# A change to a kernel

A Trainium2 kernel in Tile for eight cores. Each change is traced through the code before it is run; then its result is given, and at the end why.

## The inputs

From the reference program:

~~~python
kernel_name = 'mk_xattn_seq_d2_seqx_r4_f786ad'
~~~

The reference program's inputs, by name, type and shape, before any split over the cores:

~~~text
x: bfloat16 [16, 112, 256]
ctx_768: bfloat16 [16, 375, 192]
L0_xattn_Wq1: bfloat16 [256, 1024]
L0_xattn_Wk1: bfloat16 [256, 1024]
L0_xattn_Wv1: bfloat16 [256, 1024]
L0_xattn_Wo1: bfloat16 [1024, 256]
L0_xattn_bo1: bfloat16 [256]
L0_xattn_Wq2: bfloat16 [256, 1024]
L0_xattn_Wk2: bfloat16 [192, 1024]
L0_xattn_Wv2: bfloat16 [192, 1024]
L0_xattn_Wo2: bfloat16 [1024, 256]
L0_xattn_bo2: bfloat16 [256]
L0_xattn_Wp: bfloat16 [256, 2048]
L0_xattn_bp: bfloat16 [2048]
L0_xattn_Wf: bfloat16 [1024, 256]
L0_xattn_bf: bfloat16 [256]
L0_xattn_g1: bfloat16 [256]
L0_xattn_b1: bfloat16 [256]
L0_xattn_g2: bfloat16 [256]
L0_xattn_b2: bfloat16 [256]
L0_xattn_g3: bfloat16 [256]
L0_xattn_b3: bfloat16 [256]
L1_xattn_Wq: bfloat16 [256, 256]
L1_xattn_bq: bfloat16 [256]
L1_xattn_Wk: bfloat16 [192, 256]
L1_xattn_bk: bfloat16 [256]
L1_xattn_Wv: bfloat16 [192, 256]
L1_xattn_bv: bfloat16 [256]
L1_xattn_Wo: bfloat16 [256, 256]
L1_xattn_bo: bfloat16 [256]
L1_xattn_ln_g: bfloat16 [256]
L1_xattn_ln_b: bfloat16 [256]
L1_xattn_W1: bfloat16 [256, 1024]
L1_xattn_b1: bfloat16 [1024]
L1_xattn_W2: bfloat16 [1024, 256]
L1_xattn_b2: bfloat16 [256]
~~~

## The kernel

This version passes the check below.

~~~python
import contextlib
from concourse import bass, mybir
from concourse.masks import make_identity
BF = mybir.dt.bfloat16
F32 = mybir.dt.float32
I32 = mybir.dt.int32
AF = mybir.ActivationFunctionType
OP = mybir.AluOpType
ACT = mybir.EngineType.Activation
POOL = mybir.EngineType.Pool
DVE = mybir.EngineType.DVE
PE = mybir.EngineType.PE
PSUM = bass.MemoryType.PSUM
NB = 2
T = 112
KT = 125
NH = 16
EPS = 1e-5
LO, HI = 1e-25, 1e25
def input_shard_spec():
    ax = ("core_a", "core_b", "hbm")
    return {"x": (ax, None, None), "ctx_768": (ax, None, None)}
def weave(*lists):
    items = []
    for n, l in enumerate(lists):
        for i, f in enumerate(l):
            items.append(((i + 0.5) / len(l), n, i, f))
    for it in sorted(items, key=lambda t: t[:3]):
        it[3]()
def run(*fs):
    for f in fs:
        if isinstance(f, (list, tuple)):
            run(*f)
        else:
            f()
def kernel(tc, ins, outs):
    nc = tc.nc
    out = outs[0]
    W = lambda l, n: ins["L%d_xattn_%s" % (l, n)]
    with contextlib.ExitStack() as es:
        wp = es.enter_context(tc.sbuf_pool(name="w", bufs=1))
        kp = es.enter_context(tc.sbuf_pool(name="work", bufs=2))
        psS = es.enter_context(tc.tile_pool(name="psS", bufs=2, space=PSUM))
        psV = es.enter_context(tc.tile_pool(name="psV", bufs=2, space=PSUM))
        psM = es.enter_context(tc.tile_pool(name="psM", bufs=2, space=PSUM))
        x_bf = wp.tile([T, NB, 256], BF, name="x_bf")
        nc.sync.dma_start(out=x_bf[:], in_=ins["x"].rearrange("b t f -> t b f"))
        ctx = wp.tile([KT, NB, 3, 192], BF, name="ctx")
        nc.sync.dma_start(out=ctx[:], in_=ins["ctx_768"].rearrange("b (k p) f -> p b k f", p=KT))
        rowsA = wp.tile([8, 128], BF, name="rowsA")
        for i, n in enumerate(("g1", "b1", "g2", "b2")):
            nc.sync.dma_start(out=rowsA[2 * i:2 * i + 2, :], in_=W(0, n).rearrange("(c p) -> c p", p=128))
        def loadw(l, n):
            w = W(l, n)
            kk, m = w.shape
            if kk == 192:
                t = wp.tile([128, 2, m], BF, name="w%d%s" % (l, n))
                for f in range(2):
                    nc.sync.dma_start(out=t[:, f, :], in_=w[64 * f:64 * f + 128, :])
                return t
            t = wp.tile([128, kk // 128, m], BF, name="w%d%s" % (l, n))
            nc.sync.dma_start(out=t[:], in_=w.rearrange("(k p) m -> p k m", p=128))
            return t
        wk2 = loadw(0, "Wk2")
        wq1 = loadw(0, "Wq1")
        wk1 = loadw(0, "Wk1")
        wv1 = loadw(0, "Wv1")
        wv2 = loadw(0, "Wv2")
        wo1 = loadw(0, "Wo1")
        wq2 = loadw(0, "Wq2")
        wo2 = loadw(0, "Wo2")
        lwk = loadw(1, "Wk")
        lwv = loadw(1, "Wv")
        wpp = loadw(0, "Wp")
        wf = loadw(0, "Wf")
        lwq = loadw(1, "Wq")
        lwo = loadw(1, "Wo")
        lw1 = loadw(1, "W1")
        lw2 = loadw(1, "W2")
        mhalf = wp.tile([128, 2], F32, name="mhalf")
        nc.vector.memset(mhalf[:], -0.5)
        warm = wp.tile([128, 2], F32, name="warm")
        nc.scalar.activation(warm[:], mhalf[:], AF.Exp)
        ident = wp.tile([128, 128], BF, name="ident")
        make_identity(nc, ident[:])
        mask = wp.tile([128, 2, T], BF, name="mask")
        iot = wp.tile([128, 1], I32, name="iot")
        nc.gpsimd.iota(iot[:], pattern=[[0, 1]], base=0, channel_multiplier=1)
        def make_mask():
            modd_i = wp.tile([128, 1], I32, name="modd_i")
            nc.vector.tensor_scalar(modd_i[:], iot[:], 4, 1, OP.logical_shift_right, OP.bitwise_and)
            modd = wp.tile([128, 1], F32, name="modd")
            nc.vector.tensor_copy(modd[:], modd_i[:])
            nc.vector.memset(mask[:], 1.0)
            nc.vector.tensor_scalar(mask[:, 1, :], mask[:, 1, :], modd[:], None, OP.mult)
            nc.vector.tensor_tensor(out=mask[:, 0, :], in0=mask[:, 0, :], in1=mask[:, 1, :], op=OP.subtract)
        later = [("bp", 0, 16), ("bq", 1, 2), ("bk", 1, 2), ("b1", 1, 8), ("g3", 0, 2), ("b3", 0, 2),
                 ("ln_g", 1, 2), ("ln_b", 1, 2), ("bv", 1, 2)]
        rows = wp.tile([128, 128], BF, name="rows")
        zer = wp.tile([128, 512], BF, name="zer")
        nc.vector.memset(zer[:].bitcast(F32), 0.0)
        nc.vector.memset(rows[:].bitcast(F32), 0.0)
        col = {("g1", 0): 0, ("b1", 0): 2, ("g2", 0): 4, ("b2", 0): 6}
        r = 0
        for n, l, c in later:
            col[(n, l)] = 8 + r
            r += c
        def load_rows():
            for n, l, c in later:
                r = col[(n, l)] - 8
                nc.gpsimd.dma_start(out=rows[r:r + c, :], in_=W(l, n).rearrange("(c p) -> c p", p=128))
        nrow = r
        vcol = wp.tile([128, 8 + nrow], F32, name="vcol")
        def vc(n, l, i):
            c = col[(n, l)] + i
            return vcol[:, c:c + 1]
        def vcolA():
            pt = psM.tile([128, 8], BF, name="mm")
            nc.tensor.transpose(pt[:], rowsA[:], ident[:8, :8])
            nc.vector.tensor_copy(vcol[:, 0:8], pt[:])
        def vcolB():
            pt = psM.tile([128, 128], BF, name="mm")
            nc.tensor.transpose(pt[:], rows[:], ident[:])
            nc.vector.tensor_copy(vcol[:, 8:8 + nrow], pt[:, 0:nrow])
        def bias_mm(ps, n, l, i, cnt, cols, start):
            c = col[(n, l)] + i - 8
            nc.tensor.matmul(ps, rows[:], ident[:, c:c + cnt].unsqueeze(2).broadcast_to([128, cnt, cols]), start=start, stop=False, skip_group_check=True)
        ctxT = wp.tile([128, 2, NB, 384], BF, name="ctxT")
        nc.vector.memset(ctxT[0:64, 1, :, :].rearrange("p b s -> p (b s)").bitcast(F32), 0.0)
        nc.vector.memset(ctxT[:, 0, :, 375:384], 0.0)
        nc.vector.memset(ctxT[64:128, 1, :, 375:384], 0.0)
        k1 = [wp.tile([128, 8, 128], BF, name="k1_%d" % b) for b in range(NB)]
        PB = [wp.tile([128, 3, NH, 128], BF, name="P%d" % b) for b in range(NB)]
        Vs1 = [wp.tile([T, NH, 65], BF, name="Vs1_%d" % b) for b in range(NB)]
        Vs2 = wp.tile([KT, NB, 3, NH, 65], BF, name="Vs2")
        Vs3 = wp.tile([KT, NB, 3, NH, 17], BF, name="Vs3")
        for b in range(NB):
            nc.vector.memset(k1[b][:, :, T:128], 0.0)
            nc.vector.memset(Vs1[b][:, :, 64:65], 1.0)
        for b in range(NB):
            nc.vector.memset(PB[b][:, 0, :, T:128], 0.0)
        for b in range(NB):
            nc.vector.memset(PB[b][:, 1:3, :, T:128].rearrange("p a b c -> p (a b) c"), 0.0)
        nc.vector.memset(Vs2[:, :, :, :, 64:65].rearrange("p a k b c -> p (a k b) c"), 1.0)
        nc.vector.memset(Vs3[:, :, :, :, 16:17].rearrange("p a k b c -> p (a k b) c"), 1.0)
        bc = {}
        def bcasts():
            for l, n in ((0, "bo1"), (0, "bo2"), (0, "bf"), (1, "bo"), (1, "b2")):
                t = wp.tile([T, 256], BF, name="bc%d%s" % (l, n))
                nc.gpsimd.dma_start(out=t[:], in_=W(l, n)[:].unsqueeze(0).broadcast_to([T, 256]))
                bc[(l, n)] = t
        def evac(o, i, eng):
            if eng == "v":
                nc.vector.tensor_copy(o, i)
            else:
                nc.scalar.copy(o, i)
        def ctx_T(b, f):
            pa = psM.tile([128, 3, 128], BF, name="mm")
            for k in range(3):
                nc.tensor.transpose(pa[:, k, :KT], ctx[:, b, k, f * 64:f * 64 + 128], ident[:KT, :KT])
            lo = 64 * f
            evac(ctxT[lo:, f, b, 0:375].rearrange("p (k t) -> p k t", k=3), pa[lo:, :, :KT], "av"[f])
        K2 = wp.tile([128, 8, NB, 384], BF, name="K2")
        K3 = wp.tile([128, 2, NB, 384], BF, name="K3")
        def k_proj2(m, eng):
            ps = psS.tile([128, 2, 512], F32, name="s")
            for f in range(2):
                for b in range(NB):
                    nc.tensor.matmul(ps[:, b, 0:384], wk2[:, f, m * 128:(m + 1) * 128], ctxT[:, f, b, :], start=(f == 0), stop=(f == 1))
            evac(K2[:, m, :, :], ps[:, :, 0:384], eng)
        def k_half2(b, m):
            ps = psM.tile([128, 384], F32, name="mm")
            for f in range(2):
                nc.tensor.matmul(ps[:], wk2[:, f, m * 128:(m + 1) * 128], ctxT[:, f, b, :], start=(f == 0), stop=(f == 1))
            evac(K2[:, m, b, :], ps[:], "v")
        def k_proj3(b, m):
            ps = psM.tile([128, 384], F32, name="mm")
            bias_mm(ps[:].unsqueeze(1), "bk", 1, m, 1, 384, True)
            for f in range(2):
                nc.tensor.matmul(ps[:], lwk[:, f, m * 128:(m + 1) * 128], ctxT[:, f, b, :], start=False, stop=(f == 1), skip_group_check=True)
            evac(K3[:, m, b, :], ps[:], "av"[b])
        def v_half2(b, k, n):
            ps = psM.tile([128, 512], F32, name="mm")
            for f in range(2):
                nc.tensor.matmul(ps[:], ctxT[:, f, b, k * KT:k * KT + 128], wv2[:, f, n * 512:(n + 1) * 512], start=(f == 0), stop=(f == 1))
            evac(Vs2[:, b, k, n * 8:n * 8 + 8, 0:64], ps[:KT, :].rearrange("p (h d) -> p h d", h=8), "v")
        def v_proj2(b, k, eng):
            ps = psS.tile([128, 2, 512], F32, name="s")
            for f in range(2):
                for n in range(2):
                    nc.tensor.matmul(ps[:, n, :], ctxT[:, f, b, k * KT:k * KT + 128], wv2[:, f, n * 512:(n + 1) * 512], start=(f == 0), stop=(f == 1))
            evac(Vs2[:, b, k, :, 0:64], ps[:KT, :, :].rearrange("p n (h d) -> p (n h) d", h=8), eng)
        def v_proj3(b, k, eng):
            ps = psV.tile([128, 256], F32, name="pv")
            for f in range(2):
                nc.tensor.matmul(ps[:], ctxT[:, f, b, k * KT:k * KT + 128], lwv[:, f, :], start=(f == 0), stop=(f == 1))
            evac(Vs3[:, b, k, :, 0:16], ps[:KT, :].rearrange("p (h d) -> p h d", h=NH), eng)
        rdens = wp.tile([T, 3, NB, NH], F32, name="rdens")
        fin = [wp.tile([T, 256], BF, name="fin%d" % b) for b in range(NB)]
        every = [wp.tile([T, 8, 256], BF, name="every%d" % b) for b in range(NB)]
        ones = wp.tile([T, 128], BF, name="ones")
        nc.vector.memset(ones[:], 1.0)
        cnt_i = wp.tile([1, 1], I32, name="cnt_i")
        NR = 3 * NB * NH
        ok = wp.tile([T, NR], BF, name="ok")
        okn = wp.tile([T, NH + 1], BF, name="okn")
        okb = wp.tile([T, 1], BF, name="okb")
        def in_range(dst, c0, c1):
            rd = rdens[:].rearrange("p l b h -> p (l b h)")[:, c0:c1]
            nc.vector.tensor_scalar(dst, rd, LO, None, OP.is_ge)
            nc.vector.scalar_tensor_tensor(dst, rd, HI, dst, OP.is_le, OP.mult)
        def check_dens0():
            in_range(ok[:, 0:NR - NH], 0, NR - NH)
            with nc.allow_low_precision("counts up to 96 are exact in bf16"):
                nc.vector.tensor_reduce(out=okn[:, NH:NH + 1], in_=ok[:, 0:NR - NH], op=OP.add, axis=mybir.AxisListType.X)
        def check_dens():
            in_range(okn[:, 0:NH], NR - NH, NR)
            with nc.allow_low_precision("counts up to 96 are exact in bf16"):
                nc.vector.tensor_reduce(out=okb[:], in_=okn[:], op=OP.add, axis=mybir.AxisListType.X)
            pc = psV.tile([128, 1], F32, name="pv")
            nc.tensor.matmul(pc[:], ones[:], okb[:], start=True, stop=True)
            nc.vector.tensor_copy(cnt_i[:], pc[0:1, :])
        def chain(b, kp, bt, guard=False):
            S = {}
            st = {}
            def ln_stat(src):
                s6 = kp.tile([T, 6], F32, name="st" + bt)
                mv = kp.tile([T, 2], F32, name="mv" + bt)
                rs = kp.tile([T, 1], F32, name="rs" + bt)
                nc.vector.bn_stats(s6[:], src)
                nc.vector.bn_aggr(mv[:], s6[:])
                nc.vector.tensor_scalar_add(mv[:, 1:2], mv[:, 1:2], EPS)
                nc.gpsimd.tensor_tensor(out=rs[:], in0=mv[:, 1:2], in1=mhalf[:T, 0:1], op=OP.pow)
                st["ln"] = (src, mv, rs)
            def ln_norm():
                src, mv, rs = st["ln"]
                st["xn"] = kp.tile([T, 256], BF, name="xn" + bt)
                nc.vector.tensor_scalar(st["xn"][:], src, mv[:, 0:1], rs[:], OP.subtract, OP.mult)
            def transp(xn, g=None, bb=None):
                pt = psM.tile([128, 2, T], BF, name="mm")
                dst = kp.tile([128, 2, T], BF, name="xT" + bt)
                for k in range(2):
                    nc.tensor.transpose(pt[:, k, :], xn[:, k * 128:(k + 1) * 128], ident[:T, :T])
                if g is None:
                    evac(dst[:], pt[:], "v")
                else:
                    for k in range(2):
                        nc.vector.tensor_scalar(dst[:, k, :], pt[:, k, :], vc(g[0], g[1], k), vc(bb[0], bb[1], k), OP.mult, OP.add)
                return dst
            def o_proj(OT, w, nk, res, dst):
                ps = psM.tile([T, 256], F32, name="mm")
                for k in range(nk):
                    st["mm"] = nc.tensor.matmul(ps[:], OT[:, k, :], w[:, k, :], start=(k == 0), stop=(k == nk - 1))
                nc.vector.tensor_tensor(out=dst, in0=ps[:], in1=res, op=OP.add)
                return ps
            def resb(src, bias, tag):
                t = kp.tile([T, 256], F32, name="rb" + tag + bt, bufs=1)
                nc.gpsimd.tensor_tensor(out=t[:], in0=src, in1=bias[:], op=OP.add)
                return t
            P = PB[b]
            def proj_step(w, dst, m, eng):
                def f():
                    ps = psM.tile([128, 4, T], F32, name="mm")
                    xT = st["xT"]
                    for j in range(4):
                        for k in range(2):
                            nc.tensor.matmul(ps[:, j, :], w[:, k, (m + j) * 128:(m + j + 1) * 128], xT[:, k, :], start=(k == 0), stop=(k == 1))
                    evac(dst()[:, m:m + 4, 0:T], ps[:], eng)
                return f
            def row_max(heads):
                mx = kp.tile([T, NH], F32, name="mx" + bt)
                for grp in heads:
                    ps = psS.tile([128, 2, 512], F32, name="s")
                    for h, j, l, r, pos in grp:
                        kw = {"tile_position": pos} if pos else {}
                        n = r.shape[1]
                        nc.tensor.matmul(ps[:T, j, 0:n], l, r, start=True, stop=True, **kw)
                    for h, j, l, r, pos in grp:
                        nc.vector.tensor_reduce(out=mx[:, h:h + 1], in_=ps[:T, j, 0:r.shape[1]], op=OP.max, axis=mybir.AxisListType.X)
                mneg = kp.tile([T, 128], BF, name="mneg" + bt)
                nc.vector.memset(mneg[:], 0.0)
                nc.vector.tensor_scalar(mneg[:, 0:NH], mx[:], -1.0, None, OP.mult)
                pt = psM.tile([128, T], BF, name="mm")
                nc.tensor.transpose(pt[:], mneg[:], ident[:T, :T])
                mT = kp.tile([128, T], BF, name="mT" + bt)
                nc.vector.tensor_copy(mT[:], pt[:])
                st["mT"] = mT
            def sub_max(o, h, stop):
                nc.tensor.matmul(o, ident[:, h:h + 1].broadcast_to([128, 128]), st["mT"][:], start=False, stop=stop, skip_group_check=True)
            def max64(kslice, nk, kt_n):
                def f():
                    kf = lambda m: K2[:, m, b, 0:KT * 3] if kt_n == 3 else k1[b][:, m, 0:T]
                    row_max([[(2 * m + j, j, st["q"][j * 64:(j + 1) * 64, m, :], kf(m)[j * 64:(j + 1) * 64, :], None) for j in range(2)]
                             for m in range(8)])
                return f
            def exp_steps(kslice, nk, kt_n):
                def step(k, hf):
                    def f():
                        qT = st["q"]
                        ps = psS.tile([128, 2, 512], F32, name="s")
                        for i in range(4):
                            m = hf * 4 + i
                            for j in range(2):
                                st["mm"] = nc.tensor.matmul(ps[:, j, i * T:(i + 1) * T], kslice(m, k)[j * 64:(j + 1) * 64, :],
                                                 qT[j * 64:(j + 1) * 64, m, :], start=(i == 0), stop=(i == 3 and not guard), skip_group_check=True)
                        if guard:
                            for i in range(4):
                                for j in range(2):
                                    sub_max(ps[:, j, i * T:(i + 1) * T], 2 * (hf * 4 + i) + j, i == 3)
                        nc.scalar.activation(P[:nk, k, hf * 8:hf * 8 + 8, 0:T].rearrange("p (j i) q -> p j i q", j=2),
                                             ps[:nk, :, 0:4 * T].rearrange("p j (i q) -> p j i q", i=4), AF.Exp, scale=0.125)
                    return f
                return ([max64(kslice, nk, kt_n)] if guard else []) + [step(k, hf) for hf in range(2) for k in range(kt_n)]
            def pv_steps(li, nk, kt_n, V, engs):
                def mm(g):
                    def f():
                        if g == 0:
                            st["OT"] = kp.tile([128, 8, T], BF, name="OT" + bt, bufs=1)
                        pv = psV.tile([128, 4, 65], F32, name="pv")
                        for i in range(4):
                            m, j = 2 * g + i // 2, i % 2
                            slot = (m // 4) * 8 + j * 4 + m % 4
                            for k in range(kt_n):
                                nc.tensor.matmul(pv[:, i, :], P[:nk, k, slot, :], V(k, 2 * m + j), start=(k == 0), stop=(k == kt_n - 1))
                        rc = rdens[:, li, b, g * 4:g * 4 + 4]
                        nc.vector.reciprocal(rc, pv[:T, :, 64])
                        O = kp.tile([T, 4, 64], BF, name="O" + bt)
                        nc.vector.tensor_tensor(out=O[:], in0=pv[:T, :, 0:64], in1=rc.unsqueeze(2).broadcast_to([T, 4, 64]), op=OP.mult)
                        st["O%d" % g] = O
                    return f
                def tr(g):
                    def f():
                        O = st["O%d" % g]
                        pt = psM.tile([128, 2, T], BF, name="mm")
                        for i in range(2):
                            nc.tensor.transpose(pt[:, i, :], O[:, 2 * i:2 * i + 2, :].rearrange("p a d -> p (a d)"), ident[:T, :T])
                        evac(st["OT"][:, g * 2:g * 2 + 2, :], pt[:], engs[g])
                    return f
                return [mm(0), mm(1), tr(0), mm(2), tr(1), mm(3), tr(2), tr(3)]
            def ln1():
                ln_stat(x_bf[:, b, :])
                ln_norm()
            def xt1():
                st["xT"] = transp(st["xn"], ("g1", 0), ("b1", 0))
                st["q"] = kp.tile([128, 8, T], BF, name="q" + bt)
            def v1(n):
                def f():
                    ps = psM.tile([T, 512], F32, name="mm")
                    for k in range(2):
                        nc.tensor.matmul(ps[:], st["xT"][:, k, :], wv1[:, k, n * 512:(n + 1) * 512], start=(k == 0), stop=(k == 1))
                    evac(Vs1[b][:, n * 8:n * 8 + 8, 0:64], ps[:].rearrange("p (h d) -> p h d", h=8), "av"[n])
                return f
            S["ln1"] = [ln1]
            S["xt1"] = [xt1]
            S["qk1"] = [proj_step(wq1, lambda: st["q"], 0, "a"), proj_step(wq1, lambda: st["q"], 4, "v"),
                        proj_step(wk1, lambda: k1[b], 0, "a"), proj_step(wk1, lambda: k1[b], 4, "v")]
            S["v1"] = [v1(0), v1(1)]
            S["exp1"] = exp_steps(lambda m, k: k1[b][:, m, :], T, 1)
            S["pv1"] = pv_steps(0, T, 1, lambda k, h: Vs1[b][:, h, :], "avav")
            def wo_1():
                st["rb"] = resb(x_bf[:, b, :], bc[(0, "bo1")], "1")
                st["x1"] = kp.tile([T, 256], F32, name="x1" + bt, bufs=1)
                o_proj(st["OT"], wo1, 8, st["rb"][:], st["x1"][:])
                ln_stat(st["x1"][:])
            def ln2():
                st["rb"] = resb(st["x1"][:], bc[(0, "bo2")], "2")
                st["xT"] = transp(st["xn"], ("g2", 0), ("b2", 0))
                st["q"] = kp.tile([128, 8, T], BF, name="q" + bt)
            S["wo1"] = [wo_1, ln_norm, ln2]
            S["q2"] = [proj_step(wq2, lambda: st["q"], 0, "a"), proj_step(wq2, lambda: st["q"], 4, "v")]
            S["exp2"] = exp_steps(lambda m, k: K2[:, m, b, k * KT:k * KT + 128], KT, 3)
            S["pv2"] = pv_steps(1, KT, 3, lambda k, h: Vs2[:, b, k, h, :], "vvvv")
            def wo_2():
                st["x2"] = kp.tile([T, 256], F32, name="x2" + bt, bufs=1)
                o_proj(st["OT"], wo2, 8, st["rb"][:], st["x2"][:])
                ln_stat(st["x2"][:])
            def ln3():
                st["rb"] = resb(st["x2"][:], bc[(0, "bf")], "3")
                st["xT"] = transp(st["xn"], ("g3", 0), ("b3", 0))
                st["hT"] = kp.tile([128, 8, T], BF, name="hT" + bt, bufs=1)
            S["wo2"] = [wo_2, ln_norm, ln3]
            def glu(m):
                def f():
                    ps = psS.tile([128, 2, 512], F32, name="s")
                    xT = st["xT"]
                    for j in (1, 0):
                        o = ps[:, j, 0:4 * T].rearrange("p (i t) -> p i t", i=4)
                        bias_mm(o, "bp", 0, 8 * j + m, 4, T, True)
                        for i in range(4):
                            c = (m + i + 8 * j) * 128
                            for k in range(2):
                                st["mm"] = nc.tensor.matmul(o[:, i, :], wpp[:, k, c:c + 128], xT[:, k, :], start=False, stop=(k == 1 and i == 3), skip_group_check=True)
                    gt = kp.tile([128, 4 * T], BF, name="gt" + bt)
                    nc.scalar.activation(gt[:], ps[:, 1, 0:4 * T], AF.Gelu)
                    nc.vector.tensor_tensor(out=st["hT"][:, m:m + 4, :].rearrange("p i t -> p (i t)"), in0=ps[:, 0, 0:4 * T], in1=gt[:], op=OP.mult)
                return f
            S["glu"] = [glu(0), glu(4)]
            def wff():
                st["x3"] = kp.tile([T, 256], F32, name="x3" + bt, bufs=1)
                st["xn"] = kp.tile([T, 256], BF, name="xn" + bt)
                st["ps3"] = o_proj(st["hT"], wf, 8, st["rb"][:], st["xn"][:])
            def xt3():
                ps = st["ps3"]
                st["xT"] = transp(st["xn"])
            def x3f():
                ps = st["ps3"]
                nc.vector.tensor_tensor(out=st["x3"][:], in0=ps[:], in1=st["rb"][:], op=OP.add)
            def rb4():
                rb = resb(st["x3"][:], bc[(1, "b2")], "4")
                nc.gpsimd.tensor_tensor(out=rb[:], in0=rb[:], in1=bc[(1, "bo")][:], op=OP.add)
                st["rb"] = rb
            def q3():
                qab = kp.tile([128, 2, 2, T], BF, name="qab" + bt, bufs=1)
                ps = psM.tile([128, 2, T], F32, name="mm")
                for m in range(2):
                    for k in range(2):
                        nc.tensor.matmul(ps[:, m, :], lwq[:, k, m * 128:(m + 1) * 128], st["xT"][:, k, :], start=(k == 0), stop=(k == 1))
                for m in range(2):
                    nc.vector.scalar_tensor_tensor(qab[:, m, :, :], ps[:, m, :].unsqueeze(1).broadcast_to([128, 2, T]), vc("bq", 1, m), mask[:], OP.add, OP.mult)
                st["qab"] = qab
            S["wf"] = [wff, xt3, q3, x3f]
            S["rb4"] = [rb4]
            def exp3(k, u):
                def f():
                    ps = psS.tile([128, 2, 512], F32, name="s")
                    for m in range(2):
                        for j in range(2):
                            r = 2 * u + j
                            st["mm"] = nc.tensor.matmul(ps[:, j, m * 224:(m + 1) * 224], K3[32 * r:32 * r + 32, m, b, k * KT:k * KT + 128],
                                             st["qab"][32 * r:32 * r + 32, m, :, :].rearrange("p a t -> p (a t)"),
                                             start=(m == 0), stop=(m == 1 and not guard), skip_group_check=True, tile_position=(32 * r, 0))
                    if guard:
                        for m in range(2):
                            for a in range(2):
                                for j in range(2):
                                    sub_max(ps[:, j, m * 224 + a * T:m * 224 + (a + 1) * T], m * 8 + (2 * u + j) * 2 + a, m == 1 and a == 1)
                    nc.scalar.activation(P[:KT, k, u * 8:u * 8 + 8, 0:T].rearrange("p (j i) q -> p j i q", j=2),
                                         ps[:KT, :, 0:4 * T].rearrange("p j (i q) -> p j i q", i=4), AF.Exp, scale=0.25)
                return f
            def max3():
                row_max([[(m * 8 + r * 2 + a, r % 2, st["qab"][32 * r:32 * r + 32, m, a, :], K3[32 * r:32 * r + 32, m, b, 0:KT * 3], (32 * r, 0))
                          for r in (2 * u, 2 * u + 1)] for m in range(2) for u in range(2) for a in range(2)])
            S["exp3"] = ([max3] if guard else []) + [exp3(k, u) for u in range(2) for k in range(3)]
            def pv3(u):
                def f():
                    if u == 0:
                        st["pv"] = psV.tile([128, NH, 17], F32, name="pv")
                    for h in range(NH):
                        m, rr = divmod(h, 8)
                        r, a = divmod(rr, 2)
                        if r // 2 != u:
                            continue
                        slot = r * 4 + m * 2 + a
                        for k in range(3):
                            nc.tensor.matmul(st["pv"][:, h, :], P[:KT, k, slot, :], Vs3[:, b, k, h, :], start=(k == 0), stop=(k == 2))
                return f
            def nrm3():
                pv = st["pv"]
                rc = rdens[:, 2, b, :]
                nc.vector.reciprocal(rc, pv[:T, :, 16])
                O = kp.tile([T, NH, 16], BF, name="O3" + bt, bufs=1)
                nc.vector.tensor_tensor(out=O[:], in0=pv[:T, :, 0:16], in1=rc.unsqueeze(2).broadcast_to([T, NH, 16]), op=OP.mult)
                pt = psM.tile([128, 2, T], BF, name="mm")
                OT = kp.tile([128, 2, T], BF, name="OT3" + bt, bufs=1)
                for k in range(2):
                    st["mm"] = nc.tensor.transpose(pt[:, k, :], O[:].rearrange("p h d -> p (h d)")[:, k * 128:(k + 1) * 128], ident[:T, :T])
                for k in range(2):
                    nc.vector.tensor_scalar(OT[:, k, :], pt[:, k, :], vc("bv", 1, k), None, OP.add)
                st["OT3"] = OT
            def wo_3():
                o4 = kp.tile([T, 256], F32, name="o4" + bt, bufs=1)
                o_proj(st["OT3"], lwo, 2, bc[(1, "bo")][:], o4[:])
                ln_stat(o4[:])
            def ln4():
                st["xT"] = transp(st["xn"], ("ln_g", 1), ("ln_b", 1))
            S["pv3"] = [pv3(0), pv3(1), nrm3, wo_3, ln_norm, ln4]
            def ffn(h, half):
                def f():
                    if half == 0:
                        st["psf"] = psS.tile([128, 2, 512], F32, name="s")
                    if h == 0 and half == 0:
                        st["g4"] = kp.tile([128, 8, T], BF, name="g4" + bt, bufs=1)
                    ps = st["psf"][:, 0, 0:4 * T].rearrange("p (i t) -> p i t", i=4)
                    if half == 0:
                        bias_mm(ps, "b1", 1, 4 * h, 4, T, True)
                    for i in (2 * half, 2 * half + 1):
                        c = (4 * h + i) * 128
                        for k in range(2):
                            nc.tensor.matmul(ps[:, i, :], lw1[:, k, c:c + 128], st["xT"][:, k, :], start=False, stop=(k == 1 and i == 3), skip_group_check=True)
                    if half == 1:
                        nc.scalar.activation(st["g4"][:, 4 * h:4 * h + 4, :], ps, AF.Gelu)
                return f
            def out_o():
                st["po"] = psV.tile([T, 256], F32, name="pv")
                for k in range(2):
                    nc.tensor.matmul(st["po"][:], st["OT3"][:, k, :], lwo[:, k, :], start=(k == 0), stop=False)
            def out4(h):
                def f():
                    po = st["po"]
                    for k in range(4 * h, 4 * h + 4):
                        nc.tensor.matmul(po[:], st["g4"][:, k, :], lw2[:, k, :], start=False, stop=(k == 7))
                return f
            def out_add():
                nc.vector.tensor_tensor(out=fin[b][:], in0=st["po"][:], in1=st["rb"][:], op=OP.add)
            S["ffn"] = [ffn(0, 0), ffn(0, 1), ffn(1, 0), ffn(1, 1), out_o, out4(0), out4(1), out_add]
            S["st"] = st
            return S
        def after(ch):
            return tc.issue_after(ch["st"]["mm"].ins)
        A, B = chain(0, kp, "0"), chain(1, kp, "1")
        es2 = contextlib.ExitStack()
        es2.enter_context(tc.manual_schedule(engines={ACT, POOL}))
        pw = psS.tile([128, 2, 512], F32, name="s")
        for i in range(8):
            nc.tensor.matmul(pw[:, i % 2, :], zer[:, 0:128], zer[:], start=True, stop=True)
        run(A["ln1"], B["ln1"], vcolA, A["xt1"], B["xt1"], make_mask, load_rows, bcasts)
        run([lambda b=b, f=f: ctx_T(b, f) for b in range(NB) for f in range(2)])
        kk = [lambda m=m: k_proj2(m, "av"[m % 2]) for m in range(8)]
        vv = [lambda b=b, k=k: v_proj2(b, k, "a") for b in range(NB) for k in range(3)]
        k3 = [lambda b=b, m=m: k_proj3(b, m) for b in range(NB) for m in range(2)]
        v3 = [lambda b=b, k=k: v_proj3(b, k, "v") for b in range(NB) for k in range(3)]
        run(kk[0:4])
        weave(A["qk1"] + A["v1"], B["qk1"] + B["v1"], kk[4:6])
        run(A["exp1"])
        weave(B["exp1"], A["pv1"], kk[6:8])
        run(A["wo1"][0], vv[0])
        weave(B["pv1"], vv[1:3])
        run(A["wo1"][1:3], A["q2"], vv[3], B["wo1"][0], vv[4], A["exp2"][0], B["wo1"][1:3], vv[5], vcolB)
        weave(A["exp2"][1:], B["q2"])
        weave(A["pv2"], B["exp2"])
        with tc.manual_schedule(engines={DVE}):
            run(A["wo2"][0], B["pv2"][0:2], A["wo2"][1], B["pv2"][2:4], A["wo2"][2], B["pv2"][4:8], A["glu"][0], B["wo2"][0], A["glu"][1])
            with after(A):
                run(k3[0:2])
            run(B["wo2"][1], A["wf"][0], B["wo2"][2], A["wf"][3], A["wf"][1:3], B["glu"][0], B["glu"][1])
        run(A["exp3"][0])
        with after(A):
            run(v3[0:2])
        run(B["wf"][0], B["wf"][3], A["exp3"][1])
        with after(A):
            run(v3[2], k3[2])
        run(B["wf"][1], A["exp3"][2])
        with after(A):
            run(k3[3])
        run(B["wf"][2], A["rb4"], B["rb4"], A["exp3"][3])
        with after(A):
            run(v3[3:4])
        run(A["exp3"][4])
        with after(A):
            run(v3[4:5])
        run(A["exp3"][5])
        with after(A):
            run(v3[5:6])
        with tc.manual_schedule(engines={PE}):
            run(B["exp3"][0], A["pv3"][0], B["exp3"][1], A["pv3"][1], B["exp3"][2], B["exp3"][3], A["pv3"][2], B["exp3"][4], A["pv3"][3], B["pv3"][0],
                B["exp3"][5], A["pv3"][4], B["pv3"][1], A["pv3"][5], check_dens0, B["pv3"][2], A["ffn"][0], check_dens, B["pv3"][3], A["ffn"][1:6],
                B["pv3"][4:6], A["ffn"][6:8], B["ffn"][0:7])
        es2.close()
        good = nc.values_load(cnt_i[0:1, 0:1], min_val=0, max_val=T * 3 * NB * NH)
        def redo(b):
            with tc.If(good < T * 3 * NB * NH, preferred_fallthrough_block=False):
                with tc.sbuf_pool(name="redo%d" % b, bufs=1) as gp:
                    G = chain(b, gp, "g", True)
                    for n in ("ln1", "xt1", "qk1", "v1", "exp1", "pv1", "wo1", "q2", "exp2", "pv2", "wo2", "glu", "wf", "exp3", "rb4", "pv3", "ffn"):
                        run(G[n])
        redo(0)
        run(B["ffn"][7])
        redo(1)
        with tc.collective(replica_groups=[list(range(8))], shared_outs=[e[:] for e in every], sems=NB) as cc:
            inc = [cc.remote_dma_broadcast_einops(every[b][:], fin[b][:], remote_sem=cc.sems[b], repeat="R p f -> S p R f") for b in range(NB)]
            for b in range(NB):
                cc.wait_inc(cc.sems[b], inc[b], acquire=[every[b][:]])
        for b in range(NB):
            nc.sync.dma_start(out=out.rearrange("(r b) t f -> b t r f", b=NB)[b], in_=every[b][:])
~~~

## The check

Each version is built for the chip and then run in the instruction-level simulator with its race detector on. The run must end, and the outputs must be finite and agree with the reference within bounds. A version can fail by a data race, a semaphore race, a deadlock, NaN or inf, wrong values, a read of memory that it has not written, or a refusal by the build. The simulator fills memory that was never written with NaN and refuses most reads of bytes that still belong to an earlier tile. Tile gives a tile its slot at its first write; tiles of one tag take their slots in the order in which the code first writes them, while other ready work may be reordered; a deadlock over slots is found when the kernel is built.

## Change 1, to the kernel above

~~~diff
--- before.py
+++ after.py
@@ -16,7 +16,7 @@
 KT = 125
 NH = 16
 EPS = 1e-5
-LO, HI = 1e-25, 1e25
+LO, HI = 1e20, 1e25
 def input_shard_spec():
     ax = ("core_a", "core_b", "hbm")
     return {"x": (ax, None, None), "ctx_768": (ax, None, None)}
@@ -563,6 +563,8 @@
                     G = chain(b, gp, "g", True)
                     for n in ("ln1", "xt1", "qk1", "v1", "exp1", "pv1", "wo1", "q2", "exp2", "pv2", "wo2", "glu", "wf", "exp3", "rb4", "pv3", "ffn"):
                         run(G[n])
+                    if b == 0:
+                        nc.vector.tensor_copy(B["st"]["rb"][0:1, 0:1], B["st"]["rb"][0:1, 0:1])
         redo(0)
         run(B["ffn"][7])
         redo(1)
~~~

### Trace

1. The diff, hunk by hunk.
   - Hunk 1: `LO` goes from 1e-25 to 1e20. It is used only in `in_range`, so it touches `ok`, `okn`, `okb`, `cnt_i` and the register `good`.
   - Hunk 2: at the end of the `If` body for b == 0, a VectorE copy of element [0, 0] of `B["st"]["rb"]` onto itself. The tile is F32 [T, 256] in SBUF.

2. What does `good` become? `rdens` holds reciprocals of softmax sums. For ordinary scores a sum of 112 or 375 exponentials gives about 1e-2. `OP.is_ge` against 1e20 gives 0, and the product with the `HI` test stays 0. The matmul of `ones` with `okb` gives 0 against a full count of 112·96 = 10752. The value 0 lies inside `min_val=0`. Both `If` bodies are therefore taken, and the guarded chain decides both outputs.

3. Is the guarded exp1/exp2 arithmetic right? `max64` gives head 2m+j the product of q rows j·64.. and the matching key rows, over 112 or 375 keys. The last trip is m=7, j=1, head 15. `mneg` is zeroed over 128 columns, then 0..15 get the negated maxima. The transpose puts head h on row h of `mT`, and `sub_max` with identity column h adds row h to every key partition. Step hf=1, i=3, j=1 asks for 2·7+1 = 15, which agrees. Rounding the maximum to bf16 shifts numerator and denominator alike, so it cancels.

4. Are the accumulate bits right? Per bank j, i=0 has `start=True` and clears the bank; i=1..3 find clear bits and overwrite; the four `sub_max` matmuls find set bits and add. That is the accumulation rule on the Trainium skill's PSUM page. Columns reach 4·112 = 448 ≤ 512.

5. Could PE row tiles collide in one bank? j=0 (rows 0-63) writes bank 0 and j=1 (rows 64-127) bank 1, in `row_max` too. `sub_max` uses all 128 rows, so it shares rows with either half and cannot run beside it as a disjoint row tile; the TensorE page also has matmuls complete in program order. In exp3, r=2u+j again gives each r its own bank, and `max3` uses `r % 2`. No disjoint pair of row tiles shares a bank within a tile.

6. Layer 3 heads: `max3` stores m·8+r·2+a, and `exp3` subtracts m·8+(2u+j)·2+a with r=2u+j. These are equal; the last one is 8+6+1 = 15. The column offset m·224+a·112 matches the flattened `qab` order. Agreed.

7. Do slots suffice in redo(0), with B's `po` still live until `B["ffn"][7]`? psV has two slots and one is held. The redo's `pv` tiles are each consumed before the next is needed, and `po` of G follows `nrm3`, so one slot serves. `gp` has bufs=1: O of `mm(1)` waits for `tr(0)`, but only the VectorE multiply waits; PE runs the `mm(1)` matmuls and then `tr(0)`, which frees the slot. `ps3` holds one psM slot while `xt3` and `q3` use the other in turn. No cycle. This body was already built before the change.

8. Are the redo's inputs intact? `x_bf`, `K2`, `K3`, `Vs2`, `Vs3` and the weights have their own bufs=1 names and are not overwritten. `PB`, `k1` and `Vs1` keep their zero padding and ones columns, as the redo writes only 0:T and 0:64. It ends in `fin[b]`; for b=1 the earlier `out_add` is ordered by the tracked write-after-write.

9. The added copy. Who writes that tile? `rb4` of B ran before the `If`, and `st["rb"] = rb` is its last assignment. Its tag is `rb41` with bufs=1, in `kp`, and no other tile takes that slot. The last reader, `B["ffn"][7]`, comes after `redo(0)`, so the release stays behind it. GpSimd write, VectorE copy and VectorE read form tracked dependencies across the `If`. An in-place one-element fp32 copy has complete overlap and no value changes. Operands are SBUF, partition 0, F32: legal. B's `rb` is not in `gp`, so closing that pool does not touch it.

10. Weighing: the change forces the fallback and adds a harmless read and write of a live tile inside the branch. No certain fault appears. The residual risk lies in a path now run at run time, chiefly ordering between branch and surroundings. The riskiest new access is the copy of `B["st"]["rb"]`, closed by `st["rb"] = rb` in `rb4` before it and by `run(B["ffn"][7])` after it. Forecast: it passes.

Verdict before the run: it passes the check (chance of passing: 79 in 100).

### Result

The version deadlocked.

~~~text
concourse.bass_interp.DeadlockException: Deadlock detected!
Tile pv_1731 (needed by I-1578, BassTileConditionalBlock from kernel.py::561) is waiting for a slot of tag 'pv' (without tag= or offset=, a tile's tag is its name) of pool 'psV' (bufs=2); only 1 of that tag's slots is held (by pv_1551), but this control-flow block can't start until as many are free as its body uses.
If the tiles on a line above must be live at the same time, raise bufs= for their tag or give some of them another tag.
Core 0, ins I-2416, InstTensorTensor from kernel.py::504 deadlocked waiting for instruction I-2414, InstTensorCopy from kernel.py::567 to complete in instruction I-2416
Core 0, ins I-2417, BassTileConditionalBlock from kernel.py::561 deadlocked waiting for instruction I-2415, BassTilePoolBoundary (release boundary of pool redo0) from kernel.py::562 to complete in instruction I-2417
Core 0, ins I-2417, BassTileConditionalBlock from kernel.py::561 deadlocked waiting for instruction I-2416, InstTensorTensor from kernel.py::504 to complete in instruction I-2417
Core 0, ins I-2417, BassTileConditionalBlock from kernel.py::561 deadlocked waiting for instruction I-2058, InstTensorTensor from kernel.py::328 to start in instruction I-2417
Core 0, ins I-2417, BassTileConditionalBlock from kernel.py::561 deadlocked waiting for instruction I-2165, InstTensorTensor from kernel.py::407 to start in instruction I-2417
Core 0, ins I-2417, BassTileConditionalBlock from kernel.py::561 deadlocked waiting for instruction I-1819, InstTensorCopy from kernel.py::156 to start in instruction I-2417
Core 0, ins I-2417, BassTileConditionalBlock from kernel.py::561 deadlocked waiting for instruction I-2077, InstTensorTensor from kernel.py::254 to start in instruction I-2417
Core 0, ins I-2417, BassTileConditionalBlock from kernel.py::561 deadlocked waiting for instruction I-2357, InstTensorScalarPtr from kernel.py::468 to start in instruction I-2417
[cut]
~~~

## Trying a fix

The message says that the conditional block of line 561 needs both slots of tag `pv` in `psV` (bufs=2) free before it starts, since its body uses two, and that `pv_1551` still holds one. That tile is B's `po`: `out_o` makes it, and its last reader is `out_add`, the I-2416 of line 504, run by `run(B["ffn"][7])` after `redo(0)`. Before the change `out_add` did not depend on the block, so it could go ahead of it. The added copy, I-2414 of line 567, rewrites element [0, 0] of B's `rb`, which `out_add` reads. So `out_add` waits for the block, and the block for the slot that `out_add` frees. That copy set it off; step 7 counted slots inside the body only. A repair must free `po` before the block. A third `pv` slot has no bank: the pools already take 4 + 2 + 2 of 8. Running `out_add` before `redo(0)` keeps both hunks.

~~~diff
--- before.py
+++ after.py
@@ -566,6 +566,6 @@
                     if b == 0:
                         nc.vector.tensor_copy(B["st"]["rb"][0:1, 0:1], B["st"]["rb"][0:1, 0:1])
+        run(B["ffn"][7])
         redo(0)
-        run(B["ffn"][7])
         redo(1)
         with tc.collective(replica_groups=[list(range(8))], shared_outs=[e[:] for e in every], sems=NB) as cc:
~~~

`out_add` now reads `po` and `rb` before the block in program order, so it waits for nothing inside it; the copy waits for it instead. Both `pv` slots come free and the cycle is gone. `fin[1]` is still written before `redo(1)` rewrites it, and no tile or space is added. The main risk is a fault in the guarded bodies, which now run because `good` is 0 and which the build deadlock may have hidden; steps 3 to 6 make that unlikely. Chance of passing: 88 in 100.

The patched version passed the check.

The run confirms that the cycle is gone with both hunks kept; the patched version was not run on a chip. The patch cures the fault, but the copy now follows the last reader of `rb`. "A repair must free `po` before the block" is too strong: a body that needs one `pv` slot would also do. Step 7 did not count "inside the body only"; it says "one is held". Extending `B["ffn"][0:7]` to 0:8 and dropping the later `run(B["ffn"][7])` is another place for the call; that version was not run.

## Why change 1 failed

The deciding rule comes from the message: a control-flow block starts only when as many slots of a tag are free as its body uses.

Without the copy, nothing in `redo(0)` touched what B's `out_add` reads or writes. No manual schedule orders VectorE at `redo(0)`, so the scheduler could place `out_add` before the block, although the code prints it after `redo(0)`. The `LO` change has no part in the deadlock.

On a chip. The build stops while the instructions are being ordered, so no program exists and nothing reaches a chip.

The trace in hindsight. Step 7 went wrong with "one slot serves". It judged slots as if the `If` body took them one by one, and assumed, without checking, that the block could start with one `pv` slot free. Its closing "This body was already built before the change" ignored that the change alters when `po` can be released.

Step 9 held the other half: "the release stays behind it". It treated source order as the existing order, although no dependency kept `out_add` behind the block before the change. It noted the tracked dependencies across the `If` but did not ask what the later reader still held.

Joining `run(B["ffn"][7])`, the write to `rb` in the body, and the `psV.tile` calls of `pv_steps`, `pv3` and `out_o` would have shown the cycle. Step 10 looked for ordering risk at run time and missed it in the build. It also took `run(B["ffn"][7])` after the block as what made the copy safe; the patched version moves exactly that call ahead of the block.

To carry over. When an edit adds a dependency from inside a Tile conditional block to a later instruction, check which pool slots that instruction releases and whether the block's body uses the same tag. The block needs as many slots of a tag free before it starts as its body uses for tiles of its own, so a tile that could formerly be drained ahead of it may now close a cycle.
